# A change to a kernel

A Trainium2 kernel in raw Bass. Each change is traced through the code before it is run; then its result is given, and at the end why.

## The inputs

The reference program's inputs, by name, type and shape:

~~~text
x: float32 [8, 128, 512]
ctx_4096: float32 [8, 128, 512]
L0_attn_w_in: float32 [1284, 512]
L0_attn_conv_w: float32 [768, 4]
L0_attn_conv_b: float32 [768]
L0_attn_A_log: float32 [4]
L0_attn_D: float32 [4]
L0_attn_dt_bias: float32 [4]
L0_attn_w_out: float32 [512, 512]
L0_attn_ln1_w: float32 [512]
L0_attn_ln2_w: float32 [512]
L0_attn_gate_w: float32 [1792, 512]
L0_attn_up_w: float32 [1792, 512]
L0_attn_down_w: float32 [512, 1792]
L0_ffn_W_up: float32 [512, 512]
L0_ffn_gate_w: float32 [4, 512]
L0_ffn_expert_bias: float32 [4]
L0_ffn_lora_A: float32 [4, 8, 512]
L0_ffn_lora_B: float32 [4, 512, 8]
~~~

## The kernel

This version passes the check below. Parts that the changes do not touch are left out, as marked.

~~~python
from contextlib import ExitStack
import concourse.bass as bass
from concourse import mybir
F32 = mybir.dt.float32
F32R = mybir.dt.float32r
BF16 = mybir.dt.bfloat16
ALU = mybir.AluOpType
ACT = mybir.ActivationFunctionType
AX = mybir.AxisListType
LN_EXP = "natural_log_exp_and_others"
P = 128
D = 512
DC = D // P
B = 8
L = 128
TOK = B * L
HALF = TOK // 2
HB = B // 2
H = 4
INTER = 1792
NM = INTER // P
E = 4
RANK = 8
EPS = 1e-5
FUTURE = 1e30
CH = 1024
N_IN = 11
N_CONV = 6
IN_CHUNKS = (N_IN + 1) // 2
OUT_CHUNK = IN_CHUNKS
GU_CHUNK = OUT_CHUNK + 2
LOOP_CHUNK = GU_CHUNK + 2
N_CHUNKS = LOOP_CHUNK + 3 * (NM // 2)
RAW = 3
SEGS = ((0, 8), (8, 10), (10, 12), (12, 14))
PIECES = ((0, 2), (2, 6), (6, 14))
IN_ORDER = ((0, 0), (1, 0), (0, 1), (1, 1)) + tuple((m, hf) for m in range(2, N_IN) for hf in range(2))
N_CONST = 11
def raw_slot(n):
    return (n - LOOP_CHUNK) % RAW
def build(nc, x, ctx, ctxT, wstream, conv_w, conv_b, a_log, d_skip, dt_bias, ln1_w, ln2_w,
          gate_lora, expert_bias, lora_b, out):
    es = ExitStack()
    with es:
        def sb(name, shape, dt=F32):
            return es.enter_context(nc.sbuf_tensor(name, shape, dt))
        def sem(name):
            return es.enter_context(nc.semaphore(name))
# ... lines 49 to 51 left out
        x2S = cols[:, 4 * NM * P:8192].rearrange("p (s n) -> p s n", s=2)
# ... lines 53 to 56 left out
        rows = sb("rows", [P, B, D])
# ... lines 58 to 78 left out
        u1 = tmp[:, 0:512]
        u2 = tmp[:, 512:1536].rearrange("p (b n) -> p b n", b=2)
        u3 = tmp[:, 1536:2048]
        qT = tmp[:, 2048:2560]
        x2T = tmp[:, 2560:3072]
        ex = tmp[:, 3072:3200]
        exT = tmp[:, 3200:3328]
# ... lines 86 to 102 left out
        zmT = sb("zmT", [3 * E * RANK, P], F32R)
# ... lines 104 to 107 left out
        rst = sb("rst", [P, 2, B])
        mv = small[:, 17:23].rearrange("p (k s) -> p k s", k=3)
        lrs = small[:, 9:12]
        sm = small[:, 12:15]
        gm = small[:, 15:17]
        bank = [es.enter_context(nc.psum_tensor(f"bank{i}", [P, D], F32)) for i in range(8)]
        x_in = [sem(f"x_in{t}") for t in range(B)]
        const_in = sem("const_in")
        ln1_in = sem("ln1_in")
        raw_in = [sem(f"raw_in{i}") for i in range(RAW)]
        ctx_in = [sem(f"ctx_in{i}") for i in range(2)]
        stored = sem("stored")
        pool_setup = sem("pool_setup")
        zm_clear = sem("zm_clear")
        vec_setup = sem("vec_setup")
        expa_ok = sem("expa_ok")
        w_hi = sem("w_hi")
        w_lo = sem("w_lo")
        ring_lo = sem("ring_lo")
        sq1, lr1, rs1, hn1 = sem("sq1"), sem("lr1"), sem("rs1"), sem("hn1")
        hT_ps, hT_hi, hT_lo = sem("hT_ps"), sem("hT_hi"), sem("hT_lo")
        ip_done, ip_used, z_done = sem("ip_done"), sem("ip_used"), sem("z_done")
        sp_step, sp_exp, sp_ln = sem("sp_step"), sem("sp_exp"), sem("sp_ln")
        dt_ok, a_ok, cs_ok = sem("dt_ok"), sem("a_ok"), sem("cs_ok")
        cv_init, cv_tap, cv_done = sem("cv_init"), sem("cv_tap"), sem("cv_done")
# ... lines 133 to 141 left out
        hid_hi, hid_lo, down_ps = sem("hid_hi"), sem("hid_lo"), sem("down_ps")
        ln_u, ln_st, ln_mv, ln_log, ln_rs, ln_out = (
            [sem(f"ln{i}_{what}") for i in (1, 2, 3)] for what in ("u", "st", "mv", "log", "rs", "out"))
        q_ps, q_ok, sc_ps, mx_ok, ex_ok = sem("q_ps"), sem("q_ok"), sem("sc_ps"), sem("mx_ok"), sem("ex_ok")
        rinv_ok, exT_ps, exT_ok, pv_ps = sem("rinv_ok"), sem("exT_ps"), sem("exT_ok"), sem("pv_ps")
        x2_ps, x2_ok, x2_hi, x2_lo = sem("x2_ps"), sem("x2_ok"), sem("x2_hi"), sem("x2_lo")
        route_ps, lg_step, z_step, zm_ok = sem("route_ps"), sem("lg_step"), sem("z_step"), sem("zm_ok")
        zmT_ps, zmT_ok, ffn_ps = sem("zmT_ps"), sem("zmT_ok"), sem("ffn_ps")
        block = es.enter_context(nc.Block())
        def tok(b):
            return bass.ts(b, L)
        def half(hf):
            return bass.ts(hf, HALF)
        def blocks(ap):
            return ap.rearrange("p (c q) -> p c q", c=DC)
        def context(t):
            return (big[:, bass.ds(t * (NM * P), D)], big[:, bass.ds(t * (NM * P) + D, D)])
        @block.sync
        def _(sp):
            def load_chunk(n):
                sp.dma_start(raw[:, raw_slot(n), :], wstream[n]).then_inc(raw_in[raw_slot(n)], 16)
            for t in range(2):
                sp.dma_start(rows[:, t, :], x[t]).then_inc(x_in[t], 16)
            sp.dma_start(ln1r, ln1_w.partition_broadcast(P)).then_inc(ln1_in, 16)
            load_chunk(0)
            for t in range(2, HB):
                sp.dma_start(rows[:, t, :], x[t]).then_inc(x_in[t], 16)
            for dst, src in ((alog[:, :], a_log), (dtb[:, :], dt_bias), (cw[:, :, :], conv_w),
                             (cb[:, :], conv_b), (dsk[:, :], d_skip.partition_broadcast(P)),
                             (ln2r, ln2_w.partition_broadcast(P)), (ga[:, :, :], gate_lora),
                             *((lb[bass.ts(i, E * RANK), :], lora_b) for i in range(3)), (eb[:, :], expert_bias.partition_broadcast(P))):
                sp.dma_start(dst, src).then_inc(const_in, 16)
            for t in range(HB, B):
                sp.dma_start(rows[:, t, :], x[t]).then_inc(x_in[t], 16)
            load_chunk(1)
            load_chunk(2)
            for n in range(RAW, LOOP_CHUNK):
                sp.wait_ge(w_lo, n - RAW + 1)
                load_chunk(n)
            for i in range(RAW):
                sp.wait_ge(w_lo, LOOP_CHUNK + i - RAW + 1)
                load_chunk(LOOP_CHUNK + i)
            with sp.Fori(1, NM // 2) as j:
                chunks = [sp.snap(3 * j + (LOOP_CHUNK + i)) for i in range(RAW)]
                for i in range(RAW):
                    if i == 0:
                        sp.wait_ge(w_lo, j + LOOP_CHUNK)
                    else:
                        sp.wait_ge(ring_lo, 2 * j + (i - 2))
                    sp.dma_start(raw[:, i, :], wstream[bass.ds(chunks[i], 1)]
                                 .rearrange("a p n -> (a p) n")).then_inc(raw_in[i], 16)
            for t in range(B):
                sp.wait_ge(hid_lo if t else first_lo, t or len(PIECES))
                if t >= 2:
                    sp.wait_ge(ctx_in[t % 2], 32 * (t // 2))
                keyT, key = context(t)
                sp.dma_start(keyT, ctxT[t]).then_inc(ctx_in[t % 2], 16)
                sp.dma_start(key, ctx[t]).then_inc(ctx_in[t % 2], 16)
            sp.wait_ge(stored, 16 * B)
        @block.gpsimd
        def _(pool):
            pool.memset(ident[:, :], 0.0).then_inc(pool_setup, 1)
            pool.memset(sel, 1.0).then_inc(pool_setup, 1)
            pool.wait_ge(pool_setup, 2)
            pool.affine_select(out=ident[:, :], in_=ident[:, :], compare_op=ALU.not_equal, fill=1.0,
                               base=0, pattern=[[-1, P]], channel_multiplier=1).then_inc(pool_setup, 1)
            pool.affine_select(out=sel, in_=sel, compare_op=ALU.is_equal, fill=0.0,
                               base=0, pattern=[[-1, H], [0, P]], channel_multiplier=1).then_inc(pool_setup, 1)
            pool.memset(future, 0.0).then_inc(pool_setup, 1)
            pool.wait_ge(pool_setup, 5)
            pool.tensor_copy(identb[:, :], ident[:, :]).then_inc(pool_setup, 1)
            pool.affine_select(out=future, in_=future, compare_op=ALU.is_ge, fill=FUTURE, base=0,
                               pattern=[[0, H], [1, L]], channel_multiplier=-1).then_inc(pool_setup, 1)
            for e in range(E):
                mm = pool.memset(codes[:, e:e + 1], float(E - e))
            mm.then_inc(pool_setup, 1)
            def lo_part(n, dst, hi):
                pool.wait_ge(w_hi, n + 1)
                pool.tensor_tensor(dst, raw[:, raw_slot(n), :], hi.bitcast(F32), ALU.subtract).then_inc(w_lo, 1)
            for n in range(IN_CHUNKS):
                lo_part(n, ringS[:, n % 2, 1, :], ringS[:, n % 2, 0, :])
            for i in range(2):
                lo_part(OUT_CHUNK + i, wdS[:, 1, bass.ts(i, CH)], wdS[:, 0, bass.ts(i, CH)])
            def skip(b):
                d = dec[:, b % 2, :, :]
                if b == 0:
                    pool.wait_ge(vec_setup, 2)
                pool.wait_ge(att_ok, H * (b + 1))
                pool.tensor_tensor(d, d, dI, ALU.add).then_inc(attd_ok, 1)
            def residual(b):
                pool.wait_ge(h_ok, b + 1)
                pool.tensor_tensor(rows[:, b, :], rows[:, b, :], acc[:, b % 2, :], ALU.add).then_inc(hx_ok, 1)
            skip(0)
            skip(1)
            for b in range(B + 1):
                if b >= 1:
                    residual(b - 1)
                if b + 2 < B:
                    skip(b + 2)
                if b == 2:
                    for i in range(2):
                        lo_part(GU_CHUNK + i, ringS[:, i, 1, :], ringS[:, i, 0, :])
            pool.memset(zm, 0.0).then_inc(zm_clear, 1)
            with pool.Fori(0, NM // 2) as j:
                pool.wait_ge(w_hi, 3 * j + (LOOP_CHUNK + 1))
                pool.tensor_tensor(wdS_t[:, bass.ds(j * CH + NM * D, CH)], raw[:, 0, :],
                                   wdS_t[:, bass.ds(j * CH, CH)].bitcast(F32), ALU.subtract).then_inc(w_lo, 1)
        IPB = 3
        N_DVE_IP = 2 + 2 * N_CONV
        def conv_product(i):
            return IN_ORDER.index((1 + i // 2, i % 2))
        def three_pass(pe, ps, a_hi, a_lo, b_hi, b_lo, first, last):
            pe.matmul(ps, a_hi, b_lo, start=first, stop=False)
            pe.matmul(ps, a_hi, b_hi, start=False, stop=False)
            return pe.matmul(ps, a_lo, b_hi, start=False, stop=last)
        @block.tensor
        def _(pe):
            def turn_h(t):
                pe.wait_ge(hn1, t + 1)
                if t >= 2:
                    pe.wait_ge(hT_lo, t - 1)
                for c in range(DC):
                    mm = pe.transpose(bank[t % 2][:, bass.ts(c, P)], hn[:, t % 2, bass.ts(c, P)], ident[:, :])
                mm.then_inc(hT_ps, 1)
# ... lines 266 to 279 left out
            def scores_of(b):
# ... lines 281 to 293 left out
                pe.transpose(bank[5][:, P + H:P + 2 * H], dt_row[:, tok(b)], ident[0:H, 0:H])
                pe.matmul(bank[6][:, :], bT[:, tok(b)], cT[:, :, tok(b)], start=True, stop=True).then_inc(s1_done, 1)
            def y_of(b):
                pe.wait_ge(attd_ok, b + 1)
                pe.wait_ge(xb_ok, b + 1)
                if b >= 1:
                    pe.wait_ge(y_gated, b)
                pe.matmul(bank[7][:, :], xb[:, b % 2, 0:P], dec[:, b % 2, :, :], start=True, stop=True) \
                    .then_inc(y_ps, 1)
# ... lines 303 to 313 left out
            def turn_h2(b, bk):
                pe.wait_ge(hn2, b + 1)
                if b >= 1:
                    pe.wait_ge(h2_lo, b if bk == 4 else B - 2)
                for c in range(DC):
                    mm = pe.transpose(bank[bk][:, bass.ts(c, P)], acc[:, b % 2, bass.ts(c, P)], ident[:, :])
                mm.then_inc(h2_ps, 1)
            def gate_up(par, hf):
                for g in range(2):
                    for c in range(DC):
                        col = g * D + c * P
                        mm = three_pass(pe, bank[4 * par + 2 * hf + g][:, :],
                                        ringS[:, par, 0, col:col + P], ringS[:, par, 1, col:col + P],
                                        colsT[:, 0, c, half(hf)], colsT[:, 1, c, half(hf)], c == 0, c == DC - 1)
                mm.then_inc(gu_done, 1)
# ... lines 329 to 355 left out
            turn_h2(B - 1, 7)
            gate_up(1, 0)
            pe.wait_ge(h2_lo, B)
            gate_up(0, 1)
            gate_up(1, 1)
            with pe.Fori(1, NM // 2) as j:
                for hf in range(2):
                    for par in range(2):
                        if hf == 0:
                            pe.wait_ge(ring_lo, 2 * j + (par - 1))
                        pe.wait_ge(hid_ok, 4 * j + (2 * hf + par - 3))
                        gate_up(par, hf)
            def down(t, par, seg, first_use):
                k0, k1 = SEGS[seg]
                if k0 == 0 and not (isinstance(t, int) and t == 0):
                    pe.wait_ge(hid_lo, t)
                    if not first_use:
                        pe.wait_ge(ln_u[0], t - 1)
                for k in range(k0, k1):
                    if isinstance(t, int) and t == 0:
                        for i, (p0, _) in enumerate(PIECES):
                            if p0 == k:
                                pe.wait_ge(first_lo, i + 1)
                    mm = three_pass(pe, bank[par][:, :], hidS[:, par, 0, bass.ts(k, P)],
                                    hidS[:, par, 1, bass.ts(k, P)], wdS[:, 0, bass.ts(k, D)],
                                    wdS[:, 1, bass.ts(k, D)], k == 0, k == NM - 1)
                if k1 == NM:
                    mm.then_inc(down_ps, 1)
            def turn_x1(t):
                pe.wait_ge(ln_out[0], t + 1)
                for c in range(DC):
                    mm = pe.transpose(bank[2][:, bass.ts(c, P)], u1[:, bass.ts(c, P)], ident[:, :])
                mm.then_inc(q_ps, 1)
            def attend(t, par):
                pe.wait_ge(q_ok, t + 1)
                pe.wait_ge(ctx_in[par], 16 * (t + 2 - par))
                keyT, _ = context(t)
                for c in range(DC):
                    mm = pe.matmul(bank[4][:, 0:P], qT[:, bass.ts(c, P)], blocks(keyT)[:, c, :],
                                   start=(c == 0), stop=(c == DC - 1))
                mm.then_inc(sc_ps, 1)
            def turn_ex(t):
                pe.wait_ge(ex_ok, t + 1)
                pe.transpose(bank[4][:, P:2 * P], ex, ident[:, :]).then_inc(exT_ps, 1)
            def mix(t):
                pe.wait_ge(exT_ok, t + 1)
                _, key = context(t)
                pe.matmul(bank[5][:, :], exT, key, start=True, stop=True).then_inc(pv_ps, 1)
            def turn_x2(t, par):
                pe.wait_ge(ln_out[1], t + 1)
                for c in range(DC):
                    mm = pe.transpose(bank[3][:, bass.ts(c, P)], u2[:, par, bass.ts(c, P)], ident[:, :])
                mm.then_inc(x2_ps, 1)
            def route_and_base(t, first_use):
                pe.wait_ge(x2_ok, t + 1)
                for c in range(DC):
                    mm = pe.matmul(bank[7][:, 0:E + E * RANK], x2T[:, bass.ts(c, P)], ga[:, c, :],
                                   start=(c == 0), stop=(c == DC - 1))
                mm.then_inc(route_ps, 1)
                pe.wait_ge(x2_lo, t + 1)
                if first_use:
                    pe.wait_ge(ring_lo, NM)
                else:
                    pe.wait_ge(ln_u[2], t)
                for c in range(DC):
                    three_pass(pe, bank[6][:, :], x2S[:, 0, bass.ts(c, P)], x2S[:, 1, bass.ts(c, P)],
                               ringS[:, c // 2, 0, bass.ts(c % 2, D)], ringS[:, c // 2, 1, bass.ts(c % 2, D)],
                               c == 0, False)
            def turn_z(t):
                pe.wait_ge(zm_ok, t + 1)
                pe.transpose(bank[7][:, P:2 * P], zm, ident[:, :]).then_inc(zmT_ps, 1)
            def lora(t):
                pe.wait_ge(zmT_ok, t + 1)
                pe.matmul(bank[6][:, :], zmT[:, :], lbS[:, :], start=False, stop=True).then_inc(ffn_ps, 1)
            def tail(t, par, d=True, a=True, f=True, first_d=False, first_f=False):
                if d:
                    down(t, par, 0, first_d)
                if a:
                    turn_x1(t - 1)
                if f:
                    turn_x2(t - 2, par)
                if d:
                    down(t, par, 1, first_d)
                if a:
                    attend(t - 1, 1 - par)
                if f:
                    route_and_base(t - 2, first_f)
                if a:
                    turn_ex(t - 1)
                if d:
                    down(t, par, 2, first_d)
                if f:
                    turn_z(t - 2)
                if a:
                    mix(t - 1)
                if d:
                    down(t, par, 3, first_d)
                if f:
                    lora(t - 2)
            pe.wait_ge(w_lo, LOOP_CHUNK + NM // 2)
            pe.wait_ge(lb_ok, 2)
            tail(0, 0, a=False, f=False, first_d=True)
            tail(1, 1, f=False, first_d=True)
            tail(2, 0, first_f=True)
            with pe.Fori(1, B // 2 - 1) as j:
                tail(2 * j + 1, 1)
                tail(2 * j + 2, 0)
            tail(B - 1, 1)
            tail(B, 0, d=False)
            tail(B + 1, 1, d=False, a=False)
        @block.scalar
        def _(act):
            def hi_part(n, dst):
                landed = sum(raw_slot(i) == raw_slot(n) for i in range(n + 1))
                act.wait_ge(raw_in[raw_slot(n)], 16 * landed)
                act.activation(dst, raw[:, raw_slot(n), :], ACT.Copy).then_inc(w_hi, 1)
            def ring_hi(n):
                if n >= 2:
                    act.wait_ge(ip_done, 4 * (n - 1))
                hi_part(n, ringS[:, n % 2, 0, :])
            def squares(i, t, src, squared):
                act.activation(sq_out, src, ACT.Square, accum_out=ssq[:, i, t:t + 1]).then_inc(squared, 1)
            def rms(i, t0, t1, squared, logged, done):
                r = rst[:, i, t0:t1]
                act.wait_ge(squared, t1)
                act.activation(r, ssq[:, i, t0:t1], ACT.Ln, bias=epsc[:, :], scale=1.0 / D).then_inc(logged, t1 - t0)
                act.wait_ge(logged, t1)
                act.activation(r, r, ACT.Exp, scale=-0.5).then_inc(done, t1 - t0)
            def norm1(t0, t1):
                for t in range(t0, t1):
                    act.wait_ge(x_in[t], 16)
                    if t:
                        act.wait_ge(sq1, t)
                    squares(0, t, rows[:, t, :], sq1)
                if t0 == 0:
                    act.wait_ge(vec_setup, 1)
                rms(0, t0, t1, sq1, lr1, rs1)
            def hi_of_hT(t):
                act.wait_ge(hT_ps, t + 1)
                act.activation(colsT[:, 0, :, tok(t)], blocks(bank[t % 2][:, :]), ACT.Copy).then_inc(hT_hi, 1)
            def softplus(hf):
                v = negcs[:, half(hf)]
                act.wait_ge(sp_step, 3 * (hf + 1))
                act.activation(v, v, ACT.Exp).then_inc(sp_exp, 1)
                act.wait_ge(sp_exp, hf + 1)
                act.activation(v, v, ACT.Ln, bias=onec[0:H, :]).then_inc(sp_ln, 1)
            def conv_last_tap(i):
                m, n = i // 2, conv_product(i)
                act.wait_ge(ip_done, n + 1)
                if i >= 2:
                    act.wait_ge(cv_done, i - 1)
                act.activation(acc[:, i % 2, :], bank[2 + n % IPB][:, :], ACT.Identity,
                               bias=cb[:, m:m + 1], scale=cw[:, m, 3:4]).then_inc(cv_init, 1)
            def conv_silu(i):
                m, hf = i // 2, i % 2
                act.wait_ge(cv_tap, 3 * (i + 1))
                dst = xT[:, half(hf)] if m == 0 else bT[:, half(hf)] if m == 1 else cT[:, m - 2, half(hf)]
                act.activation(dst, acc[:, i % 2, :], ACT.Silu).then_inc(cv_done, 1)
            def z_silu(i):
                n = N_DVE_IP + i
                act.wait_ge(ip_done, n + 1)
                if i == 0:
                    act.wait_ge(lb_ok, 2)
                act.activation(szT[:, i // 2, half(i % 2)], bank[2 + n % IPB][:, :], ACT.Silu).then_inc(z_done, 1)
            def decay(b):
                act.wait_ge(s1_done, b + 1)
                if b >= 2:
                    act.wait_ge(y_ps, b - 1)
                act.activation(xb[:, b % 2, :], bank[5][:, 0:P + 2 * H], ACT.Copy).then_inc(xb_ok, 1)
                act.wait_ge(xb_ok, b + 1)
                for h in range(H):
                    act.activation(dec[:, b % 2, h, :], bank[b % 2][:, bass.ts(h, L)], ACT.Exp,
                                   bias=xb[:, b % 2, P + h:P + h + 1], scale=-1.0).then_inc(dec_exp, 1)
            def hi_of_y(b):
                act.wait_ge(y_gated, b + 1)
                act.activation(colsT[:, 0, :, tok(b)], blocks(hn[:, b % 2, :]), ACT.Copy).then_inc(y_hi, 1)
            def norm2(b):
                act.wait_ge(h_ok, b + 1)
                squares(1, b, acc[:, b % 2, :], sq2)
                rms(1, b, b + 1, sq2, lr2, rs2)
            def hi_of_h2(b, bk):
                act.wait_ge(h2_ps, b + 1)
                act.activation(colsT[:, 0, :, tok(b)], blocks(bank[bk][:, :]), ACT.Copy).then_inc(h2_hi, 1)
            act.preload_act_table_set(LN_EXP)
            norm1(0, 2)
# ... lines 541 to 551 left out
            act.wait_ge(const_in, 16 * N_CONST)
            act.activation(expa[:, :], alog[:, :], ACT.Exp).then_inc(expa_ok, 1)
            softplus(0)
            ring_hi(1)
# ... lines 556 to 587 left out
            hi_of_h2(B - 1, 7)
            def sg(v, par, hf, first_use):
                act.wait_ge(gu_done, v + 1)
                if not first_use:
                    act.wait_ge(hid_ok, v - 1)
                act.activation(hn[:, par, :], bank[4 * par + 2 * hf][:, :], ACT.Silu).then_inc(sg_ok, 1)
            landed = [sum(raw_slot(n) == i for n in range(LOOP_CHUNK)) for i in range(RAW)]
            def loop_hi(j, i, dst):
                act.wait_ge(raw_in[i], 16 * j + 16 * (landed[i] + 1))
                act.activation(dst, raw[:, i, :], ACT.Copy).then_inc(w_hi, 1)
            def pair(j, first_use):
                sg(4 * j, 0, 0, first_use)
                sg(4 * j + 1, 1, 0, first_use)
                loop_hi(j, 0, wdS_t[:, bass.ds(j * CH, CH)])
                sg(4 * j + 2, 0, 1, False)
                loop_hi(j, 1, ringS[:, 0, 0, :])
                sg(4 * j + 3, 1, 1, False)
# ... lines 605 to 611 left out
            for k0, k1 in PIECES:
                act.activation(hidS[:, 0, 0, k0 * P:k1 * P], big[:, k0 * P:k1 * P], ACT.Copy).then_inc(first_hi, 1)
            loop_hi(NM // 2 - 1, 2, ringS[:, 1, 0, :])
            def split_hid(t, par, first_use=False):
                if not first_use:
                    act.wait_ge(down_ps, t - 1)
                act.activation(hidS[:, par, 0, :], big[:, bass.ds(t * (NM * P), NM * P)], ACT.Copy) \
                    .then_inc(hid_hi, 1)
            def rstd(i, t):
                act.wait_ge(ln_mv[i], t + 1)
                act.activation(lrs[:, i:i + 1], mv[:, i, 1:2], ACT.Ln, bias=epsc[:, :]).then_inc(ln_log[i], 1)
                act.wait_ge(ln_log[i], t + 1)
                act.activation(lrs[:, i:i + 1], lrs[:, i:i + 1], ACT.Exp, scale=-0.5).then_inc(ln_rs[i], 1)
            def store(t):
                act.wait_ge(ln_out[2], t + 1)
                act.dma_start(out[bass.ds(t, 1)].rearrange("a p n -> (a p) n"), u3).then_inc(stored, 16)
            def tail(t, par, a=True, f=True, g=True, split=True, first_split=False):
                if a:
                    rstd(0, t - 1)
                if g:
                    rstd(2, t - 3)
                if split:
                    split_hid(t + 1, 1 - par, first_split)
                if a:
                    act.wait_ge(q_ps, t)
                    act.activation(qT, bank[2][:, :], ACT.Copy).then_inc(q_ok, 1)
                if f:
                    act.wait_ge(x2_ps, t - 1)
                    act.activation(x2T, bank[3][:, :], ACT.Copy).then_inc(x2_ok, 1)
                if g:
                    store(t - 3)
                if a:
                    act.wait_ge(mx_ok, t)
                    act.activation(ex, bank[4][:, 0:P], ACT.Exp, bias=sm[:, 0:1], accum_out=sm[:, 1:2]) \
                        .then_inc(ex_ok, 1)
                    act.wait_ge(exT_ps, t)
                    act.activation(exT, bank[4][:, P:2 * P], ACT.Copy).then_inc(exT_ok, 1)
                if f:
                    act.wait_ge(zmT_ps, t - 1)
                    act.activation(zmT[:, :], bank[7][0:3 * E * RANK, P:2 * P], ACT.Copy).then_inc(zmT_ok, 1)
                if a:
                    rstd(1, t - 1)
            act.preload_act_table_set(LN_EXP)
            act.wait_ge(hid_ok, 2 * NM)
            tail(0, 0, a=False, f=False, g=False, first_split=True)
            tail(1, 1, f=False, g=False)
            tail(2, 0, g=False)
            with act.Fori(1, B // 2 - 1) as j:
                tail(2 * j + 1, 1)
                tail(2 * j + 2, 0)
            tail(B - 1, 1, split=False)
            tail(B, 0, split=False)
            tail(B + 1, 1, a=False, split=False)
            tail(B + 2, 0, a=False, f=False, split=False)
        @block.vector
        def _(v):
            v.memset(epsc[:, :], EPS)
            v.memset(ones[:, :], 1.0)
            v.memset(onec[:, :], 1.0).then_inc(vec_setup, 1)
            def norm1(t):
                v.wait_ge(rs1, t + 1)
                if t == 0:
                    v.wait_ge(ln1_in, 16)
                if t >= 2:
                    v.wait_ge(hT_ps, t - 1)
                v.scalar_tensor_tensor(out=hn[:, t % 2, :], in0=rows[:, t, :], scalar=rst[:, 0, t:t + 1],
                                       in1=ln1r, op0=ALU.mult, op1=ALU.mult).then_inc(hn1, 1)
            def low(t, src, hi_ready, done):
                v.wait_ge(hi_ready, t + 1)
                v.tensor_tensor(colsT[:, 1, :, tok(t)], blocks(src), colsT[:, 0, :, tok(t)].bitcast(F32),
                                ALU.subtract).then_inc(done, 1)
            def low1(t):
                low(t, bank[t % 2][:, :], hT_hi, hT_lo)
# ... lines 685 to 690 left out
            def softplus_in(hf):
# ... lines 692 to 694 left out
                if hf == 0:
                    v.wait_ge(const_in, 16 * N_CONST)
                v.tensor_scalar(dt_row[:, half(hf)], n_ps, dtb[:, 0:1], 0.0, ALU.add, ALU.max).then_inc(sp_step, 1)
                v.tensor_scalar(dst, n_ps, dtb[:, 0:1], None, ALU.add).then_inc(sp_step, 1)
                v.wait_ge(sp_step, 3 * hf + 2)
                v.scalar_tensor_tensor(out=dst, in0=dst, scalar=-1.0, in1=dst, op0=ALU.mult, op1=ALU.min) \
                    .then_inc(sp_step, 1)
                v.sem_inc(ip_used, 1)
            def time_steps(hf):
                h_ = half(hf)
                v.wait_ge(sp_ln, hf + 1)
                v.tensor_tensor(dt_row[:, h_], dt_row[:, h_], negcs[:, h_], ALU.add).then_inc(dt_ok, 1)
                v.wait_ge(dt_ok, hf + 1)
                v.wait_ge(expa_ok, 1)
                v.tensor_scalar(negcs[:, h_], dt_row[:, h_], expa[:, 0:1], None, ALU.mult).then_inc(a_ok, 1)
                v.wait_ge(a_ok, hf + 1)
                for b in range(HB * hf, HB * (hf + 1)):
                    v.tensor_tensor_scan(negcs[:, tok(b)], ones[:, :], negcs[:, tok(b)], 0.0,
                                         ALU.mult, ALU.add).then_inc(cs_ok, 1)
            def conv_taps(i):
                m = i // 2
# ... lines 716 to 718 left out
                for s in range(1, 4):
                    if s > 1:
                        v.wait_ge(cv_tap, 3 * i + s - 1)
                    v.scalar_tensor_tensor(out=dst[:, :, s:L], in0=src[:, :, 0:L - s],
                                           scalar=cw[:, m, 3 - s:4 - s], in1=dst[:, :, s:L],
                                           op0=ALU.mult, op1=ALU.add).then_inc(cv_tap, 1)
                v.wait_ge(cv_tap, 3 * i + 3)
                v.sem_inc(ip_used, 1)
# ... lines 727 to 744 left out
            def att(b):
                v.wait_ge(dec_exp, H * (b + 1))
                for h in range(H):
                    v.scalar_tensor_tensor(out=dec[:, b % 2, h, :], in0=bank[6][:, bass.ts(h, L)],
                                           scalar=xb[:, b % 2, P + H + h:P + H + h + 1],
                                           in1=dec[:, b % 2, h, :], op0=ALU.mult, op1=ALU.mult).then_inc(att_ok, 1)
            def gate_y(b):
                v.wait_ge(y_ps, b + 1)
                if b == 0:
                    v.wait_ge(z_done, 2 * H)
                v.tensor_tensor(blocks(hn[:, b % 2, :]), blocks(bank[7][:, :]), szT[:, :, tok(b)], ALU.mult) \
                    .then_inc(y_gated, 1)
            def add_h(b):
                v.wait_ge(op_done, b + 1)
                if b >= 2:
                    v.wait_ge(h2_ps, b - 1)
                v.tensor_tensor(acc[:, b % 2, :], bank[2 + b % 2][:, :], rows[:, b, :], ALU.add).then_inc(h_ok, 1)
            def norm2(b):
                v.wait_ge(rs2, b + 1)
                v.wait_ge(hx_ok, b + 1)
                v.scalar_tensor_tensor(out=acc[:, b % 2, :], in0=acc[:, b % 2, :], scalar=rst[:, 1, b:b + 1],
                                       in1=ln2r, op0=ALU.mult, op1=ALU.mult).then_inc(hn2, 1)
# ... lines 767 to 783 left out
            def hidden(n, m, par, hf):
                dst = hid[:, HB * hf:HB * (hf + 1), bass.ds(m * P, P)]
                v.wait_ge(sg_ok, n + 1)
                v.tensor_tensor(dst, blocks(hn[:, par, :]), blocks(bank[4 * par + 2 * hf + 1][:, :]), ALU.mult) \
                    .then_inc(hid_ok, 1)
            def ring_low(j, par):
                v.wait_ge(w_hi, 3 * j + (LOOP_CHUNK + par + 2))
                v.tensor_tensor(ringS[:, par, 1, :], raw[:, par + 1, :], ringS[:, par, 0, :].bitcast(F32),
                                ALU.subtract).then_inc(ring_lo, 1)
            def pair(j):
                hidden(4 * j, 2 * j, 0, 0)
                hidden(4 * j + 1, 2 * j + 1, 1, 0)
                hidden(4 * j + 2, 2 * j, 0, 1)
                ring_low(j, 0)
                hidden(4 * j + 3, 2 * j + 1, 1, 1)
# ... lines 799 to 802 left out
            for i, (k0, k1) in enumerate(PIECES):
                v.wait_ge(first_hi, i + 1)
                v.tensor_tensor(hidS[:, 0, 1, k0 * P:k1 * P], big[:, k0 * P:k1 * P],
                                hidS[:, 0, 0, k0 * P:k1 * P].bitcast(F32), ALU.subtract).then_inc(first_lo, 1)
            ring_low(NM // 2 - 1, 1)
            def split_hid(t, par):
                v.wait_ge(hid_hi, t)
                v.tensor_tensor(hidS[:, par, 1, :], big[:, bass.ds(t * (NM * P), NM * P)],
                                hidS[:, par, 0, :].bitcast(F32), ALU.subtract).then_inc(hid_lo, 1)
            def moments(i, t, u):
                v.wait_ge(ln_u[i], t + 1)
                v.bn_stats(stats[:, i, :], u).then_inc(ln_st[i], 1)
                v.wait_ge(ln_st[i], t + 1)
                v.bn_aggr(mv[:, i, :], stats[:, i, :]).then_inc(ln_mv[i], 1)
            def normed(i, t, u):
                v.wait_ge(ln_rs[i], t + 1)
                v.tensor_scalar(u, u, mv[:, i, 0:1], lrs[:, i:i + 1], ALU.subtract, ALU.mult).then_inc(ln_out[i], 1)
            def route(t):
                v.wait_ge(route_ps, t + 1)
                v.tensor_tensor(lg[:, 0, :], bank[7][:, 0:E], eb[:, :], ALU.add).then_inc(lg_step, 1)
                v.wait_ge(lg_step, 5 * t + 1)
                v.tensor_reduce(gm[:, 0:1], lg[:, 0, :], AX.X, ALU.max).then_inc(lg_step, 1)
                v.wait_ge(lg_step, 5 * t + 2)
                v.scalar_tensor_tensor(out=lg[:, 1, :], in0=lg[:, 0, :], scalar=gm[:, 0:1], in1=codes[:, :],
                                       op0=ALU.is_equal, op1=ALU.mult).then_inc(lg_step, 1)
                v.wait_ge(lg_step, 5 * t + 3)
                v.tensor_reduce(gm[:, 1:2], lg[:, 1, :], AX.X, ALU.max).then_inc(lg_step, 1)
                v.wait_ge(lg_step, 5 * t + 4)
                v.tensor_scalar(lg[:, 2, :], lg[:, 1, :], gm[:, 1:2], None, ALU.is_equal).then_inc(lg_step, 1)
                v.wait_ge(lg_step, 5 * t + 5)
                er = E * RANK
                z = zm[:, 3 * er:4 * er]
                v.tensor_tensor(z.rearrange("p (e r) -> p e r", e=E),
                                bank[7][:, E:E + er].rearrange("p (e r) -> p e r", e=E),
                                lg[:, 2, :].unsqueeze(2).broadcast_to([P, E, RANK]), ALU.mult).then_inc(z_step, 1)
                v.wait_ge(z_step, 2 * t + 1)
                v.tensor_copy(zm[:, 0:4 * er].rearrange("p (a b r) -> p a b r", a=2, b=2)[:, :, 0, :].bitcast(F32R),
                              z.unsqueeze(1).broadcast_to([P, 2, er])).then_inc(z_step, 1)
                v.wait_ge(z_step, 2 * t + 2)
                v.tensor_tensor(zm[:, er:2 * er].bitcast(F32R), z, zm[:, 0:er], ALU.subtract).then_inc(zm_ok, 1)
            def tail(t, par, a=True, f=True, g=True, split=True):
                if a:
                    v.wait_ge(down_ps, t)
                    v.tensor_tensor(u1, bank[1 - par][:, :], rows[:, bass.ds(t - 1, 1), :]
                                    .rearrange("p a n -> p (a n)"), ALU.add).then_inc(ln_u[0], 1)
                    moments(0, t - 1, u1)
                if g:
                    v.wait_ge(ffn_ps, t - 2)
                    if stored_wait[0]:
                        v.wait_ge(stored, 16 * (t - 3))
                    stored_wait[0] = True
                    v.tensor_tensor(u3, bank[6][:, :], u2[:, 1 - par, :], ALU.add).then_inc(ln_u[2], 1)
                    moments(2, t - 3, u3)
                if a:
                    normed(0, t - 1, u1)
                if g:
                    normed(2, t - 3, u3)
                if f:
                    v.wait_ge(x2_ok, t - 1)
                    v.tensor_copy(x2S[:, 0, :], x2T).then_inc(x2_hi, 1)
                    v.wait_ge(x2_hi, t - 1)
                    v.tensor_tensor(x2S[:, 1, :], x2T, x2S[:, 0, :].bitcast(F32), ALU.subtract).then_inc(x2_lo, 1)
                if a:
                    v.wait_ge(sc_ps, t)
                    v.tensor_reduce(sm[:, 0:1], bank[4][:, 0:P], AX.X, ALU.max, negate=True).then_inc(mx_ok, 1)
                if split:
                    split_hid(t + 1, 1 - par)
                if f:
                    route(t - 2)
                if a:
                    v.wait_ge(ex_ok, t)
                    v.reciprocal(sm[:, 2:3], sm[:, 1:2]).then_inc(rinv_ok, 1)
                    v.wait_ge(rinv_ok, t)
                    v.wait_ge(pv_ps, t)
                    v.scalar_tensor_tensor(out=u2[:, 1 - par, :], in0=bank[5][:, :], scalar=sm[:, 2:3], in1=u1,
                                           op0=ALU.mult, op1=ALU.add).then_inc(ln_u[1], 1)
                    moments(1, t - 1, u2[:, 1 - par, :])
                    normed(1, t - 1, u2[:, 1 - par, :])
            stored_wait = [False]
            v.wait_ge(zm_clear, 1)
            tail(0, 0, a=False, f=False, g=False)
            tail(1, 1, f=False, g=False)
            tail(2, 0, g=False)
            tail(3, 1)
            tail(4, 0)
            with v.Fori(2, B // 2 - 1) as j:
                tail(2 * j + 1, 1)
                tail(2 * j + 2, 0)
            tail(B - 1, 1, split=False)
            tail(B, 0, split=False)
            tail(B + 1, 1, a=False, split=False)
            tail(B + 2, 0, a=False, f=False, split=False)
def kernel(**inputs):
    import numpy as np
    from concourse import bacc
    from concourse.bass_utils import run_bass_kernel_spmd
    get = {k.replace("L0_", ""): np.asarray(v) for k, v in inputs.items()}
    def stationary(wT):
        return wT.reshape(DC, P, -1, P).transpose(2, 1, 0, 3).reshape(-1, P, D)
    w_inT = get["attn_w_in"].T
    inner = H * P
    dt_block = np.zeros((D, P), w_inT.dtype)
    dt_block[:, 0:H] = w_inT[:, 2 * inner + 2 * P:]
    in_blocks = stationary(np.concatenate([dt_block, w_inT[:, inner:2 * inner + 2 * P], w_inT[:, 0:inner],
                                           np.zeros((D, P), w_inT.dtype)], axis=1))
    gate, up = (stationary(get[k].T) for k in ("attn_gate_w", "attn_up_w"))
    def pairs(blocks):
        return blocks.reshape(-1, 2, P, D).transpose(0, 2, 1, 3).reshape(-1, P, CH)
    w_in = pairs(in_blocks)
    w_gu = np.concatenate([gate, up], axis=2)
    w_out, w_down, w_base = (pairs(get[k].T.reshape(-1, P, D)) for k in ("attn_w_out", "attn_down_w", "ffn_W_up"))
    ring = np.concatenate([w_gu, w_base])
    loop = [c for j in range(NM // 2) for c in (w_down[j], ring[2 * j + 2], ring[2 * j + 3])]
    wstream = np.concatenate([w_in, w_out, ring[0:2], np.stack(loop)])
    gate_lora = np.concatenate([get["ffn_gate_w"], get["ffn_lora_A"].reshape(E * RANK, D)]).T
    ctx = get["ctx_4096"]
    ins = {
        "x": get["x"], "ctx": ctx,
        "ctxT": ctx.transpose(0, 2, 1).reshape(B, DC, P, L).transpose(0, 2, 1, 3).reshape(B, P, D),
        "wstream": wstream,
        "conv_w": get["attn_conv_w"].reshape(N_CONV, P, 4).transpose(1, 0, 2),
        "conv_b": get["attn_conv_b"].reshape(N_CONV, P).T,
        "a_log": get["attn_A_log"].reshape(H, 1), "d_skip": get["attn_D"],
        "dt_bias": get["attn_dt_bias"].reshape(H, 1), "ln1_w": get["attn_ln1_w"], "ln2_w": get["attn_ln2_w"],
        "gate_lora": gate_lora.reshape(DC, P, -1).transpose(1, 0, 2), "expert_bias": get["ffn_expert_bias"],
        "lora_b": get["ffn_lora_B"].transpose(0, 2, 1).reshape(E * RANK, D),
    }
    nc = bacc.Bacc("TRN2", target_bir_lowering=False, num_devices=1)
    arrays, args = {}, []
    for name, a in ins.items():
        arrays[name] = np.ascontiguousarray(a)
        args.append(nc.dram_tensor(name, a.shape, F32, kind="ExternalInput").ap())
    args.append(nc.dram_tensor("out", (B, L, D), F32, kind="ExternalOutput").ap())
    build(nc, *args)
    r = run_bass_kernel_spmd(nc, [arrays], core_ids=[0])
    return r.results[0]["out"]
~~~

## The check

Each version is built for the chip and then run in the instruction-level simulator with its race detector on. The run must end, and the outputs must be finite and agree with the reference within bounds. A version can fail by a data race, a semaphore race, a deadlock, NaN or inf, wrong values, a read of memory that it has not written, or a refusal by the build. The simulator fills memory that was never written with NaN and refuses most reads of bytes that still belong to an earlier tile. The race detector takes semaphore waits and drains, with what follows from them, as order. Queue order serves between TensorE's matmuls and transposes, except in the row-tile case below; on another engine it does not order a compute instruction's write after an earlier compute instruction's read, whatever the distance. It also counts as data races, when nothing orders them, two engines on one PSUM bank and 32-partition quadrant, reads included; two matmuls from different row tiles of one tiling mode into one bank and quadrant; and two Pool instructions in which different Q7 cores both read or both write the same 16 partitions, the cores being counted from each operand's start partition. A wait on an engine's compute instruction covers its earlier compute instructions. Most reads of SBUF or PSUM bytes last written under another tensor's name are refused, padding included.

## Change 1, to the kernel above

~~~diff
--- before.py
+++ after.py
@@ -33,6 +33,7 @@
 N_CHUNKS = LOOP_CHUNK + 3 * (NM // 2)
 RAW = 3
 SEGS = ((0, 8), (8, 10), (10, 12), (12, 14))
+END_SEGS = ((0, 7), (7, 8), (8, 9), (9, 10), (10, 14))
 PIECES = ((0, 2), (2, 6), (6, 14))
 IN_ORDER = ((0, 0), (1, 0), (0, 1), (1, 1)) + tuple((m, hf) for m in range(2, N_IN) for hf in range(2))
 N_CONST = 11
@@ -365,8 +366,8 @@
                             pe.wait_ge(ring_lo, 2 * j + (par - 1))
                         pe.wait_ge(hid_ok, 4 * j + (2 * hf + par - 3))
                         gate_up(par, hf)
-            def down(t, par, seg, first_use):
-                k0, k1 = SEGS[seg]
+            def down(t, par, seg, first_use, segs=SEGS):
+                k0, k1 = segs[seg]
                 if k0 == 0 and not (isinstance(t, int) and t == 0):
                     pe.wait_ge(hid_lo, t)
                     if not first_use:
@@ -406,12 +407,13 @@
                 for c in range(DC):
                     mm = pe.transpose(bank[3][:, bass.ts(c, P)], u2[:, par, bass.ts(c, P)], ident[:, :])
                 mm.then_inc(x2_ps, 1)
-            def route_and_base(t, first_use):
+            def route(t):
                 pe.wait_ge(x2_ok, t + 1)
                 for c in range(DC):
                     mm = pe.matmul(bank[7][:, 0:E + E * RANK], x2T[:, bass.ts(c, P)], ga[:, c, :],
                                    start=(c == 0), stop=(c == DC - 1))
                 mm.then_inc(route_ps, 1)
+            def base(t, first_use=False):
                 pe.wait_ge(x2_lo, t + 1)
                 if first_use:
                     pe.wait_ge(ring_lo, NM)
@@ -439,7 +441,8 @@
                 if a:
                     attend(t - 1, 1 - par)
                 if f:
-                    route_and_base(t - 2, first_f)
+                    route(t - 2)
+                    base(t - 2, first_f)
                 if a:
                     turn_ex(t - 1)
                 if d:
@@ -460,9 +463,35 @@
             with pe.Fori(1, B // 2 - 1) as j:
                 tail(2 * j + 1, 1)
                 tail(2 * j + 2, 0)
-            tail(B - 1, 1)
-            tail(B, 0, d=False)
-            tail(B + 1, 1, d=False, a=False)
+            last = B - 1
+            down(last, 1, 0, False, END_SEGS)
+            turn_x1(last - 1)
+            turn_x2(last - 2, 1)
+            down(last, 1, 1, False, END_SEGS)
+            attend(last - 1, 0)
+            down(last, 1, 2, False, END_SEGS)
+            turn_ex(last - 1)
+            down(last, 1, 3, False, END_SEGS)
+            mix(last - 1)
+            down(last, 1, 4, False, END_SEGS)
+            route(last - 2)
+            base(last - 2)
+            turn_x2(last - 1, 0)
+            turn_x1(last)
+            turn_z(last - 2)
+            attend(last, 1)
+            lora(last - 2)
+            turn_ex(last)
+            route(last - 1)
+            mix(last)
+            base(last - 1)
+            turn_z(last - 1)
+            lora(last - 1)
+            turn_x2(last, 1)
+            route(last)
+            base(last)
+            turn_z(last)
+            lora(last)
         @block.scalar
         def _(act):
             def hi_part(n, dst):
@@ -622,9 +651,24 @@
                 act.activation(lrs[:, i:i + 1], mv[:, i, 1:2], ACT.Ln, bias=epsc[:, :]).then_inc(ln_log[i], 1)
                 act.wait_ge(ln_log[i], t + 1)
                 act.activation(lrs[:, i:i + 1], lrs[:, i:i + 1], ACT.Exp, scale=-0.5).then_inc(ln_rs[i], 1)
-            def store(t):
+            def store(t, u=u3):
                 act.wait_ge(ln_out[2], t + 1)
-                act.dma_start(out[bass.ds(t, 1)].rearrange("a p n -> (a p) n"), u3).then_inc(stored, 16)
+                act.dma_start(out[bass.ds(t, 1)].rearrange("a p n -> (a p) n"), u).then_inc(stored, 16)
+            def copy_q(t):
+                act.wait_ge(q_ps, t + 1)
+                act.activation(qT, bank[2][:, :], ACT.Copy).then_inc(q_ok, 1)
+            def copy_x2(t):
+                act.wait_ge(x2_ps, t + 1)
+                act.activation(x2T, bank[3][:, :], ACT.Copy).then_inc(x2_ok, 1)
+            def exp_scores(t):
+                act.wait_ge(mx_ok, t + 1)
+                act.activation(ex, bank[4][:, 0:P], ACT.Exp, bias=sm[:, 0:1], accum_out=sm[:, 1:2]) \
+                    .then_inc(ex_ok, 1)
+                act.wait_ge(exT_ps, t + 1)
+                act.activation(exT, bank[4][:, P:2 * P], ACT.Copy).then_inc(exT_ok, 1)
+            def copy_z(t):
+                act.wait_ge(zmT_ps, t + 1)
+                act.activation(zmT[:, :], bank[7][0:3 * E * RANK, P:2 * P], ACT.Copy).then_inc(zmT_ok, 1)
             def tail(t, par, a=True, f=True, g=True, split=True, first_split=False):
                 if a:
                     rstd(0, t - 1)
@@ -633,22 +677,15 @@
                 if split:
                     split_hid(t + 1, 1 - par, first_split)
                 if a:
-                    act.wait_ge(q_ps, t)
-                    act.activation(qT, bank[2][:, :], ACT.Copy).then_inc(q_ok, 1)
+                    copy_q(t - 1)
                 if f:
-                    act.wait_ge(x2_ps, t - 1)
-                    act.activation(x2T, bank[3][:, :], ACT.Copy).then_inc(x2_ok, 1)
+                    copy_x2(t - 2)
                 if g:
                     store(t - 3)
                 if a:
-                    act.wait_ge(mx_ok, t)
-                    act.activation(ex, bank[4][:, 0:P], ACT.Exp, bias=sm[:, 0:1], accum_out=sm[:, 1:2]) \
-                        .then_inc(ex_ok, 1)
-                    act.wait_ge(exT_ps, t)
-                    act.activation(exT, bank[4][:, P:2 * P], ACT.Copy).then_inc(exT_ok, 1)
+                    exp_scores(t - 1)
                 if f:
-                    act.wait_ge(zmT_ps, t - 1)
-                    act.activation(zmT[:, :], bank[7][0:3 * E * RANK, P:2 * P], ACT.Copy).then_inc(zmT_ok, 1)
+                    copy_z(t - 2)
                 if a:
                     rstd(1, t - 1)
             act.preload_act_table_set(LN_EXP)
@@ -659,10 +696,29 @@
             with act.Fori(1, B // 2 - 1) as j:
                 tail(2 * j + 1, 1)
                 tail(2 * j + 2, 0)
-            tail(B - 1, 1, split=False)
-            tail(B, 0, split=False)
-            tail(B + 1, 1, a=False, split=False)
-            tail(B + 2, 0, a=False, f=False, split=False)
+            last = B - 1
+            rstd(0, last - 1)
+            rstd(2, last - 3)
+            copy_q(last - 1)
+            copy_x2(last - 2)
+            store(last - 3)
+            exp_scores(last - 1)
+            rstd(1, last - 1)
+            rstd(0, last)
+            copy_x2(last - 1)
+            copy_q(last)
+            copy_z(last - 2)
+            exp_scores(last)
+            rstd(1, last)
+            rstd(2, last - 2)
+            copy_z(last - 1)
+            store(last - 2)
+            copy_x2(last)
+            rstd(2, last - 1)
+            store(last - 1, u1)
+            copy_z(last)
+            rstd(2, last)
+            store(last)
         @block.vector
         def _(v):
             v.memset(epsc[:, :], EPS)
@@ -840,58 +896,95 @@
                               z.unsqueeze(1).broadcast_to([P, 2, er])).then_inc(z_step, 1)
                 v.wait_ge(z_step, 2 * t + 2)
                 v.tensor_tensor(zm[:, er:2 * er].bitcast(F32R), z, zm[:, 0:er], ALU.subtract).then_inc(zm_ok, 1)
-            def tail(t, par, a=True, f=True, g=True, split=True):
-                if a:
-                    v.wait_ge(down_ps, t)
-                    v.tensor_tensor(u1, bank[1 - par][:, :], rows[:, bass.ds(t - 1, 1), :]
-                                    .rearrange("p a n -> p (a n)"), ALU.add).then_inc(ln_u[0], 1)
+            def add_mlp(t, par):
+                v.wait_ge(down_ps, t + 1)
+                v.tensor_tensor(u1, bank[par][:, :], rows[:, bass.ds(t, 1), :].rearrange("p a n -> p (a n)"),
+                                ALU.add).then_inc(ln_u[0], 1)
+            def add_ffn(t, par, u=u3, first_use=False, stored_tiles=None):
+                v.wait_ge(ffn_ps, t + 1)
+                if not first_use:
+                    v.wait_ge(stored, 16 * (t if stored_tiles is None else stored_tiles))
+                v.tensor_tensor(u, bank[6][:, :], u2[:, par, :], ALU.add).then_inc(ln_u[2], 1)
+            def split_x2(t):
+                v.wait_ge(x2_ok, t + 1)
+                v.tensor_copy(x2S[:, 0, :], x2T).then_inc(x2_hi, 1)
+                v.wait_ge(x2_hi, t + 1)
+                v.tensor_tensor(x2S[:, 1, :], x2T, x2S[:, 0, :].bitcast(F32), ALU.subtract).then_inc(x2_lo, 1)
+            def row_max(t):
+                v.wait_ge(sc_ps, t + 1)
+                v.tensor_reduce(sm[:, 0:1], bank[4][:, 0:P], AX.X, ALU.max, negate=True).then_inc(mx_ok, 1)
+            def add_attention(t, par):
+                v.wait_ge(ex_ok, t + 1)
+                v.reciprocal(sm[:, 2:3], sm[:, 1:2]).then_inc(rinv_ok, 1)
+                v.wait_ge(rinv_ok, t + 1)
+                v.wait_ge(pv_ps, t + 1)
+                v.scalar_tensor_tensor(out=u2[:, par, :], in0=bank[5][:, :], scalar=sm[:, 2:3], in1=u1,
+                                       op0=ALU.mult, op1=ALU.add).then_inc(ln_u[1], 1)
+            def tail(t, par, a=True, f=True, g=True, split=True, first_g=False):
+                if a:
+                    add_mlp(t - 1, 1 - par)
                     moments(0, t - 1, u1)
                 if g:
-                    v.wait_ge(ffn_ps, t - 2)
-                    if stored_wait[0]:
-                        v.wait_ge(stored, 16 * (t - 3))
-                    stored_wait[0] = True
-                    v.tensor_tensor(u3, bank[6][:, :], u2[:, 1 - par, :], ALU.add).then_inc(ln_u[2], 1)
+                    add_ffn(t - 3, 1 - par, first_use=first_g)
                     moments(2, t - 3, u3)
                 if a:
                     normed(0, t - 1, u1)
                 if g:
                     normed(2, t - 3, u3)
                 if f:
-                    v.wait_ge(x2_ok, t - 1)
-                    v.tensor_copy(x2S[:, 0, :], x2T).then_inc(x2_hi, 1)
-                    v.wait_ge(x2_hi, t - 1)
-                    v.tensor_tensor(x2S[:, 1, :], x2T, x2S[:, 0, :].bitcast(F32), ALU.subtract).then_inc(x2_lo, 1)
-                if a:
-                    v.wait_ge(sc_ps, t)
-                    v.tensor_reduce(sm[:, 0:1], bank[4][:, 0:P], AX.X, ALU.max, negate=True).then_inc(mx_ok, 1)
+                    split_x2(t - 2)
+                if a:
+                    row_max(t - 1)
                 if split:
                     split_hid(t + 1, 1 - par)
                 if f:
                     route(t - 2)
                 if a:
-                    v.wait_ge(ex_ok, t)
-                    v.reciprocal(sm[:, 2:3], sm[:, 1:2]).then_inc(rinv_ok, 1)
-                    v.wait_ge(rinv_ok, t)
-                    v.wait_ge(pv_ps, t)
-                    v.scalar_tensor_tensor(out=u2[:, 1 - par, :], in0=bank[5][:, :], scalar=sm[:, 2:3], in1=u1,
-                                           op0=ALU.mult, op1=ALU.add).then_inc(ln_u[1], 1)
+                    add_attention(t - 1, 1 - par)
                     moments(1, t - 1, u2[:, 1 - par, :])
                     normed(1, t - 1, u2[:, 1 - par, :])
-            stored_wait = [False]
             v.wait_ge(zm_clear, 1)
             tail(0, 0, a=False, f=False, g=False)
             tail(1, 1, f=False, g=False)
             tail(2, 0, g=False)
-            tail(3, 1)
+            tail(3, 1, first_g=True)
             tail(4, 0)
             with v.Fori(2, B // 2 - 1) as j:
                 tail(2 * j + 1, 1)
                 tail(2 * j + 2, 0)
-            tail(B - 1, 1, split=False)
-            tail(B, 0, split=False)
-            tail(B + 1, 1, a=False, split=False)
-            tail(B + 2, 0, a=False, f=False, split=False)
+            last = B - 1
+            add_mlp(last - 1, 0)
+            moments(0, last - 1, u1)
+            add_ffn(last - 3, 0)
+            moments(2, last - 3, u3)
+            normed(0, last - 1, u1)
+            normed(2, last - 3, u3)
+            split_x2(last - 2)
+            row_max(last - 1)
+            add_attention(last - 1, 0)
+            moments(1, last - 1, u2[:, 0, :])
+            normed(1, last - 1, u2[:, 0, :])
+            add_mlp(last, 1)
+            moments(0, last, u1)
+            normed(0, last, u1)
+            route(last - 2)
+            row_max(last)
+            split_x2(last - 1)
+            add_ffn(last - 2, 1)
+            add_attention(last, 1)
+            moments(1, last, u2[:, 1, :])
+            moments(2, last - 2, u3)
+            route(last - 1)
+            normed(1, last, u2[:, 1, :])
+            normed(2, last - 2, u3)
+            add_ffn(last - 1, 0, u=u1, first_use=True)
+            split_x2(last)
+            moments(2, last - 1, u1)
+            route(last)
+            normed(2, last - 1, u1)
+            add_ffn(last, 1, stored_tiles=last - 1)
+            moments(2, last, u3)
+            normed(2, last, u3)
 def kernel(**inputs):
     import numpy as np
     from concourse import bacc
~~~

### Trace

1. The diff, hunk by hunk.
- `END_SEGS`: five k ranges, and `down` takes `segs`.
- PE: `route_and_base` becomes `route` (bank7) and `base` (bank6, x2S, ringS). The last three tails become a flat list with `last` = 7.
- ACT: `store` takes a source `u`; helpers `copy_q`, `copy_x2`, `exp_scores`, `copy_z`; the last four tails become a flat list, with `store(last - 1, u1)`.
- DVE: helpers `add_mlp`, `add_ffn` (`first_use`, `stored_tiles`), `split_x2`, `row_max`, `add_attention`. `stored_wait` becomes `first_g=True` in tail(3). The last four tails become a flat list, in which tile 6's output goes to u1.

2. `END_SEGS` covers 0-7, 7-8, 8-9, 9-10, 10-14, all 14 blocks once. Start comes at k=0, and stop at k=13 with `down_ps` in segment 4. The wait at k0=0 is `hid_lo` ≥ 7 and `ln_u[0]` ≥ 6, both met by tail(6). Bank1 is free, since add_mlp(5) read it. This closes.

3. Helper index shift. Old tail: `q_ps` ≥ t for tile t-1; new `copy_q(t - 1)` waits t. `copy_x2(t - 2)` waits t-1, and `add_ffn(t - 3)` waits `ffn_ps` ≥ t-2 and stored ≥ 16(t-3). Tail(3) skips the stored wait as before. Values in the unchanged loops are identical.

4. Can the flat lists deadlock? Tile 6 first. turn_x1(6) needs `ln_out[0]` 7; DVE reaches normed(0,6) after add_ffn(4), whose `ffn_ps` 5 and stored 64 come from earlier tails. attend(6) needs `ctx_in[0]` 16·8 = 128, which is four tiles at 32. turn_ex(6) needs row_max(6) behind split_x2(5), fed by turn_x2(5), already issued. add_attention(6) needs mix(6), which no longer sits behind route(5). Then down ends (`down_ps` 8), route(5), base(5) (`ln_u[2]` 5).

5. Tile 7 and the rest. turn_x2(6) needs normed(1,6), and turn_x1(7) needs normed(0,7) behind add_mlp(7): available. turn_z(5) needs DVE route(5), which follows normed(0,7). attend(7) needs `q_ok` 8, behind copy_x2(6), and `ctx_in[1]` 128. lora(5) needs copy_z(5), which ACT places before exp_scores(7). turn_ex(7) needs row_max(7); mix(7) comes before base(6), whose `ln_u[2]` 6 is add_ffn(5). turn_z(6) needs route(6), lora(6) needs copy_z(6), turn_x2(7) needs normed(1,7), and base(7) needs `ln_u[2]` 7 from add_ffn(6). None of these points backwards. The chain runs to `ffn_ps` 8.

6. PSUM. Before turn_x2(6) rewrites bank3, route(5) has waited `x2_ok` 6. Before turn_x1(7) rewrites bank2, attend(6) has waited `q_ok` 7. Bank4: mix(6) waited `exT_ok` 7, which covers ACT's reads, and row_max(6) precedes them. Bank7: route(6) follows lora(5)'s `zmT_ok` 6 and turn_z(5)'s `zm_ok` 6; the same holds for route(7). Bank5: mix(7) follows turn_x2(6)'s `ln_out[1]` 7, after add_attention(6). Bank6: each base waits for the add_ffn that read it. No conflict follows.

7. Does add_attention(7,1) overwrite `u2[:, 1, :]` under add_ffn(5,1), its immediate DVE predecessor that reads it? Between them stands the reciprocal, with `v.wait_ge(rinv_ok, t + 1)` at 8. The reciprocal is issued after add_ffn(5), and a wait on an engine's compute instruction covers its earlier compute instructions. The write is ordered.

8. x2T and x2S. copy_x2(6) follows `x2_ps` 7, after PE route(5) and after DVE normed(1,6), hence after split_x2(5). split_x2(6) writes x2S after `x2_ok` 7, downstream of base(5). For tile 7, normed(1,7) stands after split_x2(6) and turn_x2(7) after base(6). Ordered.

9. New use of u1 for tile 6's output. add_ffn(6) writes u1 after `ffn_ps` 7, and PE's turn_x1(7) precedes lora(6). add_attention(7)'s read of u1 was awaited by moments(1,7) through `ln_u[1]` 8. No earlier store reads u1, so `first_use=True` leaves no hazard on u1 itself. store(6,u1) waits `ln_out[2]` 7, and nobody writes u1 after normed(2,6). mv and stats slot 2: moments(2,6) waits `ln_u[2]` 7, which covers normed(2,5).

10. Does omitting that stored wait alter what later waits mean? Earlier, every add_ffn(t), t ≥ 1, waited for 16t, that is, for the preceding store to finish, so only one store was in flight. add_ffn(5) waits 80 = stores 0 to 4, and store(5) comes after it, so this one is exact. Then ACT runs `store(last - 2)`, copy_x2(7), rstd(2,6), `store(last - 1, u1)`. None of these waits on `stored`, and add_ffn(6) on DVE does not either. store(5) (source u3) and store(6) (source u1) can therefore both be in flight, each adding 16 in parts to `stored`.

11. The last writer is `add_ffn(last, 1, stored_tiles=last - 1)`, with `v.wait_ge(stored, 96)`, before it overwrites u3. It means "store(5) has read u3". store(6) is issued once normed(2,6) has completed, and that instruction precedes this wait on DVE, so nothing holds store(6) back until 96. From 80, eight increments of store(5) and eight of store(6) also make 96. Are stores from one ACT queue completed in order? The Trainium skill's DMA page says completion is not FIFO per issuing engine, and that two DMAs in flight on one semaphore let a wait pass by the later one's early engine completions. Thus 96 can be met by different increments, with u3 still being read.

12. Could another chain order store(5)'s completion before the wait or before store(6)? SP waits on `stored` only at 128. The DVE waits after add_ffn(5) are on `ex_ok`, `rinv_ok`, `pv_ps`, `ffn_ps`, `x2_ok`, `route_ps` and the DVE/ACT step semaphores. None comes from a DMA completion. The ACT waits come from PE and DVE. Only time separates the stores. The final 128 is the full total and is sound.

13. The partly omitted functions do not bear on these lines. The sequences terminate, values and parities agree, and reuse of buffers by compute engines is ordered. The fault is the shared `stored` at 96 with two unordered DMAs behind it. Its consequence, a write of u3 over store(5)'s read, rests on the same ambiguous wait, so a semaphore race should be reported first. Some doubt remains whether the detector sees an order between same-queue stores.

Verdict before the run: it fails with a semaphore race (chance of passing: 16 in 100).

### Result

The version failed with a semaphore race.

~~~text
SemaphoreRace: DVE (I-3163) waits for semaphore $115 stored >= 96, which can be met by Activation (I-2336) (incremented it to 96) and also by Activation (I-2344) (incremented it to 112): on hardware the wait may pass after either.
~~~

## Trying a fix

Steps 10 and 11 found this fault. `I-2336` is likely `store(5)`, bringing `stored` to 96, and `I-2344` `store(6)` from u1, bringing it to 112. The DVE wait for 96 needs a count that excludes `store(6)`; its own semaphore supplies that and keeps both stores in flight.

~~~diff
--- before.py
+++ after.py
@@ -119,4 +119,5 @@
         ctx_in = [sem(f"ctx_in{i}") for i in range(2)]
         stored = sem("stored")
+        stored_u1 = sem("stored_u1")
         pool_setup = sem("pool_setup")
         zm_clear = sem("zm_clear")
@@ -199,5 +200,6 @@
                 sp.dma_start(keyT, ctxT[t]).then_inc(ctx_in[t % 2], 16)
                 sp.dma_start(key, ctx[t]).then_inc(ctx_in[t % 2], 16)
-            sp.wait_ge(stored, 16 * B)
+            sp.wait_ge(stored, 16 * (B - 1))
+            sp.wait_ge(stored_u1, 16)
         @block.gpsimd
         def _(pool):
@@ -652,7 +654,7 @@
                 act.wait_ge(ln_log[i], t + 1)
                 act.activation(lrs[:, i:i + 1], lrs[:, i:i + 1], ACT.Exp, scale=-0.5).then_inc(ln_rs[i], 1)
-            def store(t, u=u3):
+            def store(t, u=u3, done=stored):
                 act.wait_ge(ln_out[2], t + 1)
-                act.dma_start(out[bass.ds(t, 1)].rearrange("a p n -> (a p) n"), u).then_inc(stored, 16)
+                act.dma_start(out[bass.ds(t, 1)].rearrange("a p n -> (a p) n"), u).then_inc(done, 16)
             def copy_q(t):
                 act.wait_ge(q_ps, t + 1)
@@ -716,5 +718,5 @@
             copy_x2(last)
             rstd(2, last - 1)
-            store(last - 1, u1)
+            store(last - 1, u1, stored_u1)
             copy_z(last)
             rstd(2, last)
~~~

Before the wait for 96, only stores 0 to 5 can now raise `stored`, and 96 is their full total. `store(7)` follows that wait through `add_ffn(7)` and `normed(2,7)`. SP waits for 112 and for 16 on `stored_u1`, so all eight stores finish. One more semaphore should fit. The remaining risk is a second fault hidden in the reordered lists; the printed reuses of buffers and banks appear ordered, so a pass is likely. Chance of passing: 91 in 100.

The patched version passed the check.

The pass confirms that the repaired `stored` waits and the final totals of 112 and 16 satisfy the detector; the patched version was not run on a chip. The patch cures the fault and adds no order between the stores from u3 and u1. It gives up no overlap and no part of the change, only one more semaphore. `store(last - 1, u1)` is the only printed store from u1, so no other store needs mending. No hunk was tested alone.

## Why change 1 failed

The Trainium skill's DMA page gives the deciding rule: completion is not FIFO per issuing engine, and two DMAs in flight on one semaphore can satisfy a wait early. Before the change, tile 6's add waited for `stored` >= 96, and its store followed that add, so the store of tile 5 had finished first. With `first_use=True` that wait is gone, and the increments of the store of tile 6 are ordered neither after the later wait for 96 nor after those of the store of tile 5. On a chip u3 could be overwritten while still being read; that corruption was not run.

The trace in hindsight. The forecast was right, and for the real cause. Steps 10 and 11 decided it, and both hold. Step 12 is false where it says "The ACT waits come from PE and DVE": `act.wait_ge(ln_log[i], t + 1)` waits on ACT's own increment. Its conclusion stands, as that increment comes from no DMA. The message settles step 13's doubt: for the wait for 96, the detector takes no order between the increments of these two stores from their shared queue.

To carry over. When a change drops a buffer-reuse wait because one output moves to another buffer, check whether that wait also kept DMAs on a shared semaphore from overlapping, and recount every later intermediate wait on it.
